# A change to a kernel

A Trainium2 kernel in raw Bass. Each change is traced through the code before it is run; then its result is given, and at the end why.

## The inputs

From the reference program:

~~~python
kernel_name = 'mk_metaformer_d2_conv_nchw256_64aa11'
~~~

The reference program's inputs, by name, type and shape:

~~~text
x: float32 [4, 256, 32, 32]
L0_conv_ln_g: float32 [256]
L0_conv_ln_b: float32 [256]
L0_conv_w_in: float32 [256, 1024]
L0_conv_w_conv: float32 [512, 1, 3, 3]
L0_conv_b_conv: float32 [512]
L0_conv_w_xproj: float32 [4, 48, 512]
L0_conv_w_dt: float32 [4, 512, 16]
L0_conv_b_dt: float32 [4, 512]
L0_conv_A_log: float32 [4, 512, 16]
L0_conv_Ds: float32 [4, 512]
L0_conv_onorm_g: float32 [512]
L0_conv_onorm_b: float32 [512]
L0_conv_w_out: float32 [512, 256]
L0_ffn_Wr: float32 [256, 8]
L0_ffn_br: float32 [8]
L0_ffn_W1: float32 [8, 256, 256]
L0_ffn_b1: float32 [8, 256]
L0_ffn_g1: float32 [8, 256]
L0_ffn_be1: float32 [8, 256]
L0_ffn_m1: float32 [8, 256]
L0_ffn_v1: float32 [8, 256]
L0_ffn_W2: float32 [8, 256, 256]
L0_ffn_b2: float32 [8, 256]
L0_ffn_g2: float32 [8, 256]
L0_ffn_be2: float32 [8, 256]
L0_ffn_m2: float32 [8, 256]
L0_ffn_v2: float32 [8, 256]
L0_ffn_Wo: float32 [8, 256, 256]
L0_ffn_bo: float32 [8, 256]
L1_ffn_router_w: float32 [8, 256]
L1_ffn_w1: float32 [8, 682, 256]
L1_ffn_w2: float32 [8, 256, 682]
L1_ffn_w3: float32 [8, 682, 256]
~~~

## The kernel

This version passes the check below. Parts that the changes do not touch are left out, as marked.

~~~python
import concourse.bass as bass
from concourse import mybir
from contextlib import ExitStack
F32 = mybir.dt.float32
BF16 = mybir.dt.bfloat16
ALU = mybir.AluOpType
ACT = mybir.ActivationFunctionType
AX_X = mybir.AxisListType.X
P = 128
B, C, H, W = 4, 256, 32, 32
L = H * W
DI = 2 * C
DB = DI // P
NST = 16
NE = 8
R = C // 16
def front_stage(nc, x_d, win_d, lng_d, wconv_d, bconv_d, ident_d, xu_d, xc_d, sz_d):
# ... lines 18 to 24 left out
    with ExitStack() as ctx:
        def sb(name, shape, dt=F32):
            return ctx.enter_context(nc.sbuf_tensor("fr_" + name, shape, dt))
        def ps(name, shape):
            return ctx.enter_context(nc.psum_tensor("fr_" + name, shape, F32))
        def sem(name):
            s = ctx.enter_context(nc.semaphore("fr_" + name))
            numbers.append(s.num)
            return s
# ... lines 34 to 46 left out
        ident = sb("ident", [P, P])
# ... lines 48 to 80 left out
        def _(sp):
            for dst, s in ((win, win_d), (lng, lng_d), (wcv, wconv_d), (bcv, bconv_d), (ident, ident_d)):
# ... lines 83 to 249 left out
                    pool.wait_ge(s_xust, 16 * i)
                pool.wait_ge(s_nrm, 2 * i + 1)
                pool.tensor_tensor(xu[:], x[:], u[:], ALU.add).then_inc(s_xu, 1)
            body(0)
            with pool.Fori(1, B) as i:
                body(i)
        @block.vector
        def _(dve):
            dve.sem_inc(s_xi, FREE)
            def centre(i, r, t):
                dve.wait_ge(s_mean, 2 * i + r + 1)
                for c in range(CB):
                    op = dve.tensor_tensor(halves(xm[:, c, :]), halves(t[:, c, :]), stp[:], ALU.subtract)
                op.then_inc(s_xm, 1)
            def rdev(i, r):
                dve.wait_ge(s_sd, 2 * i + r + 1)
                dve.reciprocal(rs[:], sd[:]).then_inc(s_rs, 1)
                dve.wait_ge(s_rs, 2 * i + r + 1)
                for t in range(L // P):
                    op = dve.tensor_scalar(dg[:, t, :], ident[:], rs[:, t:t + 1], None, ALU.mult)
                op.then_inc(s_dg, 1)
            def scale(i, r, t):
                dve.wait_ge(s_rb, 2 * i + r + 1)
                for c in range(CB):
                    op = dve.tensor_tensor(halves(t[:, c, :]), halves(xm[:, c, :]), stp[:], ALU.mult)
                op.then_inc(s_nrm, 1)
            def taps(i, lo, hi):
                for t in range(lo, hi):
                    for k in range(DVB):
                        shifted = xpad[:, PEB + k, t // 3:t // 3 + H, t % 3:t % 3 + W]
                        sums = cacc[:, k, :].rearrange("p (a b) -> p a b", b=W)
                        tap = wcv[:, PEB + k, t:t + 1]
                        if t == 0:
                            if k == 0:
                                dve.wait_ge(s_xi, 2 * DB * i + FREE)
                                dve.wait_ge(s_xc, XC * (i - 1) + FREE)
                            op = dve.tensor_scalar(sums, shifted, tap, None, ALU.mult)
                        else:
                            dve.wait_ge(s_tap, 9 * DVB * (i - 1) + DVB * (t - 1) + k + 1)
                            op = dve.scalar_tensor_tensor(out=sums, in0=shifted, scalar=tap, in1=sums,
                                                          op0=ALU.mult, op1=ALU.add)
                        op.then_inc(s_tap, 1)
            def body(i, front, conv):
                if not front:
                    taps(i, 0, 9)
                    return
                centre(i, 0, x)
                if conv:
                    taps(i, 0, 3)
                rdev(i, 0)
                scale(i, 0, u)
                if conv:
                    taps(i, 3, 4)
                centre(i, 1, u)
                if conv:
                    taps(i, 4, 9)
                rdev(i, 1)
                scale(i, 1, xn)
                dve.wait_ge(s_nrm, 2 * i + 2)
                for c in range(CB):
                    dve.tensor_scalar(xn[:, c, :], xn[:, c, :], lng[:, c, 0:1], lng[:, c, 1:2],
                                      ALU.mult, ALU.add).then_inc(s_xn, 1)
                for v in range(2 * DB):
                    d, h = v // 2, v % 2
                    dve.wait_ge(s_pxi, 2 * DB * i + v + 1)
                    dve.tensor_copy(xpad[:, d, 1 + h * (H // 2):1 + (h + 1) * (H // 2), 1:1 + W],
                                    xip[:].rearrange("p (a b) -> p a b", b=W)).then_inc(s_xi, 1)
            dve.memset(xpad[:], 0.0).then_inc(s_pad, 1)
            dve.wait_ge(s_w, 16 * 5)
            for c in range(PEB):
                for t in range(9):
                    op = dve.tensor_scalar(dconv[:, c, t, :], ident[:], wcv[:, c, t:t + 1], None, ALU.mult)
            op.then_inc(s_dcv, 1)
            dve.wait_ge(s_pad, 1)
            rounds(dve, body)
    return range(min(numbers), max(numbers) + 1)
def scan_stage(nc, xc_d, wx_d, wdt_d, bdt_d, alog_d, ds_d, ident_d, rows_d, turn_d, ysum_d):
    KORDER = (0, 2, 1, 3)
    IMG = 16
    NG = B * IMG
# ... lines 330 to 341 stand in the diff
            return ctx.enter_context(nc.sbuf_tensor("sc_" + name, shape, dt))
        def ps(name, shape):
            return ctx.enter_context(nc.psum_tensor("sc_" + name, shape, F32))
        def sem(name):
            s = ctx.enter_context(nc.semaphore("sc_" + name))
            numbers.append(s.num)
            return s
        src = sb("src", [P, SRC, L])
        yacc = sb("yacc", [P, TB, DI])
        wx = sb("wx", [P, 4, DB, ROWS])
        wdt = sb("wdt", [ROWS, 4, DI])
        bdt = sb("bdt", [P, 4, DB])
        nega = sb("nega", [P, 4, DB, NST])
        ds4 = sb("ds4", [P, DB, 4])
        dsum = sb("dsum", [P, DB])
        skip = sb("skip", [P, DB, P])
# ... lines 358 to 364 stand in the diff
        brow = sb("brow", [P, NV, L])
        crow = sb("crow", [P, CRING, L])
        da = sb("da", [P, DAS, L])
        dbx = sb("dbx", [P, DBXS, L])
        hst = sb("hst", [P, HS, L])
        hc = sb("hc", [P, HCS, L])
        yps = ps("yps", [P, TB, P])
        ring = ps("ring", [P, TILES3, L])
        s_w, s_yst, s_cst, s_aexp = sem("weights_in"), sem("y_stored"), sem("consts"), sem("a_exp")
        s_out, s_back = sem("half_sum_out"), sem("half_sum_turned")
# ... lines 375 to 382 stand in the diff
        s_hv, s_hg = sem("hc_by_vector"), sem("hc_by_gpsimd")
        s_dra, s_drd = sem("drained_by_scalar"), sem("drained_by_vector")
        def info(g):
            return g // IMG, KORDER[g % IMG // DB], g % DB
        def unit(U):
            return U // NST, U % NST
        def is_v(U):
            return U % NST in VN
        def vrank(U):
            return U // NST * NV + sum(n < U % NST for n in VN)
        def grank(U):
            return U // NST * NGN + sum(n < U % NST for n in GN)
        def wait_hc(eng, U):
            if is_v(U):
                eng.wait_ge(s_hv, vrank(U) + 1)
            else:
                eng.wait_ge(s_hg, grank(U) + 1)
        def drained(eng, g):
            b, gs = g // IMG, g % IMG
            if gs < DB:
                eng.wait_ge(s_dra, DB * b + gs + 1)
            else:
                eng.wait_ge(s_drd, (IMG - DB) * b + gs - DB + 1)
        def halves(ap):
            return ap.rearrange("p (h l) -> p h l", h=2)
        events = {}
        def hand_out(key, released_by, count):
            events[key] = (len(events), released_by, count)
        for h in range(2):
            hand_out(("xproj", 0, h), s_xd, h + 1)
        hand_out(("bt", 0), s_bt, 1)
        hand_out(("dt", 0), s_rl, 1)
        hand_out(("ut", 0), s_ut, 1)
        for U in range(-2, NU):
            if U + 2 < NU:
                hand_out(("x", U + 2), s_h, U + 3)
                if is_v(U + 2):
                    hand_out(("h", U + 2), s_hv, vrank(U + 2) + 1)
            g, n = unit(U)
            if U >= 0 and g + 1 < NG:
                if n == DT_AT:
                    hand_out(("dt", g + 1), s_rl, g + 2)
                if n == TURN_AT:
                    hand_out(("ut", g + 1), s_ut, g + 2)
                if g % DB == 2 and g + 2 < NG:
                    kq = g // DB + 1
                    if n in XP_AT:
                        h = XP_AT.index(n)
                        hand_out(("xproj", kq, h), s_xd, 2 * kq + h + 1)
                    if n == BT_AT:
                        hand_out(("bt", kq), s_bt, kq + 1)
        order = list(events)
        def tile(*key):
            return ring[:, events[key][0] % TILES3, :]
        def wait_tile(eng, *key):
            at = events[key][0] - TILES3
            if at >= 0:
                _, released_by, count = events[order[at]]
                eng.wait_ge(released_by, count)
        block = ctx.enter_context(nc.Block())
        @block.sync
        def _(sp):
            for dst, s in ((wx, wx_d), (wdt, wdt_d), (bdt, bdt_d), (nega, alog_d), (ds4, ds_d), (ident, ident_d)):
                sp.dma_start(dst[:], s).then_inc(s_w, 16)
            def source_in(g):
                b, k, c = info(g)
                sp.dma_start(src[:, g % SRC, :], xc_d[b, k % 2, :, c, :]).then_inc(s_src[g % SRC], 16)
            def rows_out(kq):
                sp.wait_ge(s_xd, 2 * kq + 2)
                sp.dma_start(rows_d[kq % 2], xdbl[0:2 * NST, :]).then_inc(s_row, 16)
            def row(kq, r):
                return rows_d[kq % 2, r:r + 1, :].to_broadcast([P, L])
            def b_row(kq, v):
                sp.dma_start(brow[:, v, :], row(kq, VN[v])).then_inc(s_b[v], 16)
            def columns(rows, w):
                return rows.rearrange("(h t w) d -> w h t d", h=H, w=4)[w]
            def store(b):
                for w in range(4):
                    sp.dma_start(columns(ysum_d[b], w), yacc[w * W:(w + 1) * W]).then_inc(s_yst, 16)
            for g in range(SRC):
                source_in(g)
            rows_out(0)
            sp.wait_ge(s_row, 16)
            for v in range(NV):
                b_row(0, v)
            for U in range(NU):
                g, n = unit(U)
                b, k, c = info(g)
                kq, gs = g // DB, g % IMG
                if n == 0 and g >= 1 and g + SRC - 1 < NG:
                    sp.wait_ge(s_dtx, g)
                    sp.wait_ge(s_ns, NST * (g - 1) + 1)
                    if g >= 3 and (g + SRC - 1) % DB == 0:
                        sp.wait_ge(s_xp, 2 * ((g - 1) // DB) + 2)
                    source_in(g + SRC - 1)
                if n == 6 and gs == 0 and b > 0:
                    drained(sp, g - 1)
                    store(b - 1)
                if n == 6 and gs == 2 * DB:
                    drained(sp, g - 1)
                    sp.dma_start(turn_d.rearrange("(t p) d -> p t d", p=P), yacc[:]).then_inc(s_out, 16)
                if n == 10 and gs == 2 * DB:
                    sp.wait_ge(s_out, 16 * (b + 1))
                    for w in range(4):
                        sp.dma_start(yacc[w * W:(w + 1) * W], columns(turn_d, w)).then_inc(s_back, 16)
                if U >= CRING:
                    wait_hc(sp, U - CRING)
                sp.dma_start(crow[:, U % CRING, :], row(kq, NST + n)).then_inc(s_c[U % CRING], 16)
                if c == 2 and n == NST - 1 and kq + 1 < NK:
                    rows_out(kq + 1)
                if c == 3 and n == 0 and kq + 1 < NK:
                    sp.wait_ge(s_row, 16 * (kq + 2))
                done = U - CRING - 1
                if done >= 0 and done // NST % DB == 3 and is_v(done) and done // NST + 1 < NG:
                    sp.wait_ge(s_db, vrank(done) + 1)
                    b_row(done // NST // DB + 1, VN.index(done % NST))
            drained(sp, NG - 1)
            store(B - 1)
            sp.wait_ge(s_yst, 64 * B)
        @block.tensor
        def _(pe):
            def xproj(kq, h):
                _, k, _ = info(DB * kq)
                wait_tile(pe, "xproj", kq, h)
                out = tile("xproj", kq, h)[0:ROWS, 0:L // 2]
                for c in range(DB):
                    i = DB * kq + c
                    pe.wait_ge(s_src[i % SRC], 16 * (i // SRC + 1))
                    mm = pe.matmul(out, wx[:, k, c, :], halves(src[:, i % SRC, :])[:, h, :],
                                   start=(c == 0), stop=(c == DB - 1))
                mm.then_inc(s_xp, 1)
            def turn_b(kq):
                wait_tile(pe, "bt", kq)
                pe.wait_ge(s_xd, 2 * kq + 2)
                out = tile("bt", kq)
                for t in range(TB):
                    mm = pe.transpose(out[:, t * NST:(t + 1) * NST], xdbl[0:NST, t * P:(t + 1) * P],
                                      ident[0:NST, 0:NST])
                mm.then_inc(s_btp, 1)
            def dt_rows(g):
                _, k, c = info(g)
                wait_tile(pe, "dt", g)
                pe.wait_ge(s_xd, 2 * (g // DB) + 2)
                for h in range(2):
                    mm = pe.matmul(halves(tile("dt", g))[:, h, :], wdt[2 * NST:, k, c * P:(c + 1) * P],
                                   halves(xdbl[2 * NST:, :])[:, h, :], start=True, stop=True)
                mm.then_inc(s_dtp, 1)
            def turn_u(g):
                wait_tile(pe, "ut", g)
                pe.wait_ge(s_dtx, g + 1)
                out = tile("ut", g)
                for t in range(TB):
                    mm = pe.transpose(out[:, t * P:(t + 1) * P], dtx[:, g % 2, t * P:(t + 1) * P], ident[:])
# ... lines 536 to 549 stand in the diff
                for t in range(TB):
                    pe.matmul(yps[:, t, :], src[:, g % SRC, t * P:(t + 1) * P], skip[:, c, :],
                              start=(t % 4 == 0), stop=False, skip_group_check=True)
            def nsum(U):
                g, n = unit(U)
                _, k, _ = info(g)
                if n == 0:
                    if g > 0:
                        drained(pe, g - 1)
                    if k == 0:
                        skip_term(g)
                wait_hc(pe, U)
                for t in range(TB):
                    mm = pe.matmul(yps[:, t, :], hc[:, U % HCS, t * P:(t + 1) * P], ident[:],
                                   start=(n == 0 and k != 0 and t % 4 == 0), stop=(n == NST - 1),
                                   is_transpose=True, skip_group_check=True)
                mm.then_inc(s_ns, 1)
            pe.wait_ge(s_w, 16 * 6)
            xproj(0, 0)
            xproj(0, 1)
            turn_b(0)
            dt_rows(0)
            turn_u(0)
            pe.wait_ge(s_cst, 3)
            for U in range(-2, NU + 2):
                g, n = unit(U)
                if U + 2 < NU and not is_v(U + 2):
                    inputs(U + 2)
                if U >= 2:
                    nsum(U - 2)
                if U >= 0 and g + 1 < NG:
                    if n == DT_AT:
                        dt_rows(g + 1)
                    if n == TURN_AT:
                        turn_u(g + 1)
                    if g % DB == 2 and g + 2 < NG:
                        if n in XP_AT:
                            xproj(g // DB + 1, XP_AT.index(n))
                        if n == BT_AT:
                            turn_b(g // DB + 1)
        @block.scalar
        def _(act):
            act.preload_act_table_set("natural_log_exp_and_others")
            act.wait_ge(s_w, 16 * 6)
            act.activation(nega[:], nega[:], ACT.Exp).then_inc(s_aexp, 1)
            def xdbl_copy(kq, h):
                act.wait_ge(s_xp, 2 * kq + h + 1)
                if kq > 0:
                    act.wait_ge(s_dtp, DB * kq)
                    act.wait_ge(s_row, 16 * kq)
                    act.wait_ge(s_btp, kq)
                act.activation(halves(xdbl[:])[:, h, :], tile("xproj", kq, h)[0:ROWS, 0:L // 2],
                               ACT.Copy).then_inc(s_xd, 1)
# ... lines 603 to 621 stand in the diff
                a, r, pre = dtx[:, g % 2, :], dt[:, g % 2, :], tile("dt", g)
                act.wait_ge(s_dtp, g + 1)
                if g >= 2:
                    act.wait_ge(s_db, NV * (g - 1))
                    act.wait_ge(s_utp, g - 1)
                    act.wait_ge(s_da, NST * (g - 1))
                act.activation(a, pre, ACT.Abs, bias=bias).then_inc(s_ab, 1)
                act.activation(r, pre, ACT.Relu, bias=bias).then_inc(s_rl, 1)
                act.wait_ge(s_ab, g + 1)
                act.activation(a, a, ACT.Exp, scale=-1.0).then_inc(s_e, 1)
                act.wait_ge(s_e, g + 1)
                act.activation(a, a, ACT.Ln, bias=1.0).then_inc(s_ln, 1)
# ... lines 634 to 640 stand in the diff
                _, k, c = info(g)
                act.wait_ge(s_dt, g + 1)
                if is_v(U):
                    wait_tile(act, "x", U)
                    out = tile("x", U)
                else:
                    r = grank(U)
                    if r >= DAS:
                        q, m = divmod(r - DAS, NGN)
                        act.wait_ge(s_h, NST * q + GN[m] + 1)
                    out = da[:, r % DAS, :]
                act.activation(out, dt[:, g % 2, :], ACT.Exp, scale=nega[:, k, c, n:n + 1]).then_inc(s_da, 1)
            def drain(g):
                b, _, c = info(g)
                if b > 0 and c == 0:
                    act.wait_ge(s_yst, 64 * b)
                act.wait_ge(s_ns, NST * (g + 1))
                act.activation(yacc[:, :, c * P:(c + 1) * P], yps[:], ACT.Copy).then_inc(s_dra, 1)
            xdbl_copy(0, 0)
# ... lines 660 to 672 stand in the diff
                b, k, c = info(g)
                if n == 2 and g > 0 and (g - 1) % IMG < DB:
                    drain(g - 1)
                if g + 1 < NG:
                    if n == DT_AT + 1:
                        softplus(g + 1)
                    if n == TURN_AT + 1:
                        ut_copy(g + 1)
                    if c == 2 and g + 2 < NG:
                        if n - 1 in XP_AT:
# ... lines 683 to 696 stand in the diff
                pool.wait_ge(s_ln, g + 1)
                pool.wait_ge(s_rl, g + 1)
                d, x = dt[:, g % 2, :], dtx[:, g % 2, :]
                pool.tensor_tensor(d, d, x, ALU.add).then_inc(s_dt, 1)
                pool.wait_ge(s_dt, g + 1)
                pool.wait_ge(s_src[g % SRC], 16 * (g // SRC + 1))
                pool.tensor_tensor(x, d, src[:, g % SRC, :], ALU.mult).then_inc(s_dtx, 1)
            def inputs(U):
                g, n = unit(U)
                v = VN.index(n)
                r = vrank(U)
                pool.wait_ge(s_dtx, g + 1)
                pool.wait_ge(s_b[v], 16 * (g // DB + 1))
                if r >= DBXS:
                    q, m = divmod(r - DBXS, NV)
                    pool.wait_ge(s_h, NST * q + VN[m] + 1)
                pool.tensor_tensor(dbx[:, r % DBXS, :], dtx[:, g % 2, :], brow[:, v, :], ALU.mult).then_inc(s_db, 1)
            def outputs(U):
                pool.wait_ge(s_h, U + 1)
                pool.wait_ge(s_c[U % CRING], 16 * (U // CRING + 1))
                if U >= HCS:
                    pool.wait_ge(s_ns, U - HCS + 1)
                pool.tensor_tensor(hc[:, U % HCS, :], hst[:, grank(U) % HS, :], crow[:, U % CRING, :],
                                   ALU.mult).then_inc(s_hg, 1)
            deltas(0)
            for U in range(-2, NU + 1):
                if 0 <= U + 2 < NU and is_v(U + 2):
                    inputs(U + 2)
                if U >= 1 and not is_v(U - 1):
                    outputs(U - 1)
                g, n = unit(U)
                if U >= 0 and g + 1 < NG and n == DELTA_AT:
                    deltas(g + 1)
        @block.vector
        def _(dve):
            dve.wait_ge(s_w, 16 * 6)
            dve.tensor_reduce(dsum[:], ds4[:], AX_X, ALU.add).then_inc(s_cst, 1)
            dve.wait_ge(s_aexp, 1)
            dve.tensor_scalar(nega[:], nega[:], -1.0, None, ALU.mult).then_inc(s_cst, 1)
            dve.wait_ge(s_cst, 1)
            for c in range(DB):
                op = dve.tensor_scalar(skip[:, c, :], ident[:], dsum[:, c:c + 1], None, ALU.mult)
            op.then_inc(s_cst, 1)
            def scan(U):
                g, n = unit(U)
                _, k, _ = info(g)
                def ordered(ap):
                    return ap if k < 2 else ap[:, ::-1]
                dve.wait_ge(s_da, U + 1)
                if is_v(U):
                    r = vrank(U)
                    dve.wait_ge(s_db, r + 1)
                    wait_tile(dve, "h", U)
                    out, decay, inputs = tile("h", U), tile("x", U), dbx[:, r % DBXS, :]
                else:
                    r = grank(U)
                    dve.wait_ge(s_fl, r + 1)
                    if r >= HS:
                        dve.wait_ge(s_hg, r - HS + 1)
                    out, decay, inputs = hst[:, r % HS, :], da[:, r % DAS, :], tile("x", U)
                dve.tensor_tensor_scan(ordered(out), ordered(decay), ordered(inputs), 0.0,
                                       ALU.mult, ALU.add).then_inc(s_h, 1)
            def outputs(U):
                dve.wait_ge(s_h, U + 1)
                dve.wait_ge(s_c[U % CRING], 16 * (U // CRING + 1))
                if U >= HCS:
                    dve.wait_ge(s_ns, U - HCS + 1)
                dve.tensor_tensor(hc[:, U % HCS, :], tile("h", U), crow[:, U % CRING, :], ALU.mult).then_inc(s_hv, 1)
            def drain(g):
                b, _, c = info(g)
                gs = g % IMG
                dve.wait_ge(s_ns, NST * (g + 1))
                if gs < 2 * DB:
                    dve.wait_ge(s_dra, DB * b + c + 1)
                elif gs < 3 * DB:
                    dve.wait_ge(s_back, 64 * (b + 1))
                else:
                    drained(dve, g - DB)
                out = yacc[:, :, c * P:(c + 1) * P]
                dve.tensor_tensor(out, yps[:], out, ALU.add).then_inc(s_drd, 1)
            for U in range(NU):
                g, n = unit(U)
                scan(U)
                if U > 0 and is_v(U - 1):
# ... lines 781 to 783 left out
            if is_v(NU - 1):
                outputs(NU - 1)
            drain(NG - 1)
    return range(min(numbers), max(numbers) + 1)
def mix_stage(nc, ysum_d, sz_d, xu_d, on_d, wout_d, ident, wr_d, br_d, x1, tn, w0, w0t):
    CB = C // P
    TB = L // P
    FREE = 4
    VT = 2 * DB
    with ExitStack() as ctx:
        def sb(name, shape, dt=F32):
            return ctx.enter_context(nc.sbuf_tensor("mx_" + name, shape, dt))
        def ps(name, shape):
            return ctx.enter_context(nc.psum_tensor("mx_" + name, shape, F32))
        def sem(name):
            return ctx.enter_context(nc.semaphore("mx_" + name))
# ... lines 800 to 868 left out
        def _(pe):
            def turns(i):
                for v in range(VT):
# ... lines 872 to 874 left out
                    for t in range(TB // 2):
                        mm = pe.transpose(tps[:, v % 2, t * P:(t + 1) * P],
                                          y[:, h * (TB // 2) + t, c * P:(c + 1) * P], ident[:])
# ... lines 878 to 927 left out
            for t in range(TB):
                mm = pe.transpose(tps[0:NE, t // 4, t % 4 * P:(t % 4 + 1) * P], w0[:, t, :], ident[:])
            mm.then_inc(s_wt, 1)
        @block.scalar
        def _(act):
            def body(i, gate, token):
                if gate:
# ... lines 935 to 938 left out
                    for v in range(VT):
                        c = v % DB
                        act.wait_ge(s_yt, VT * i + v + 1)
                        act.activation(part(ya, v), tps[:, v % 2, :], ACT.Identity, scale=ong[:, c, 0:1],
# ... lines 943 to 969 left out
        def _(dve):
# ... lines 971 to 996 left out
            def rdev(i):
# ... lines 998 to 1000 left out
                for t in range(TB):
                    op = dve.tensor_scalar(dgb[:, t, :], ident[:], rs[:, 1, t:t + 1], None, ALU.mult)
# ... lines 1003 to 1046 left out
def soft_stage(nc, w1_d, w2_d, wo_d, bn_d, bo_d, ident, tn, x1, w0, w0t, cleared_d):
# ... lines 1048 to 1055 left out
    with ExitStack() as ctx:
        def sb(name, shape, dt=F32):
            return ctx.enter_context(nc.sbuf_tensor("so_" + name, shape, dt))
        def ps(name, shape):
            return ctx.enter_context(nc.psum_tensor("so_" + name, shape, F32))
        def sem(name):
            return ctx.enter_context(nc.semaphore("so_" + name))
# ... lines 1063 to 1105 left out
        def _(pe):
# ... lines 1107 to 1142 left out
            def turn(i, last=False):
# ... lines 1144 to 1148 left out
                for t in range(NB):
                    for c in range(CB):
                        mm = pe.transpose(tp[:, c, t * P:(t + 1) * P], acc[:, t, c * P:(c + 1) * P], ident[:])
# ... lines 1152 to 1185 left out
        def _(act):
# ... lines 1187 to 1198 left out
            def relu1(s, e):
                act.wait_ge(s_pb, 2 * s + 2)
                for o in range(CB):
# ... lines 1202 to 1205 left out
                    for out in (h1f[:, o, :], h1[:, e % 2, 0, o, :]):
                        op = act.activation(out, ap[:, o, :], ACT.Relu, scale=bns[:, 0, col:col + 1],
                                            bias=bnt[:, 0, col:col + 1])
                    op.then_inc(s_h1, 1)
            def relu2(s, e):
                act.wait_ge(s_py, 2 * s + 2)
                for o in range(CB):
                    col = e * CB + o
                    act.wait_ge(s_pb, 2 * s + o + 1 + 4)
                    act.activation(h2[:, e % 2, o, :], bp[:, o, :], ACT.Relu, scale=bns[:, 1, col:col + 1],
# ... lines 1216 to 1311 left out
def dct_stage(nc, dct_d, rw_d, lower_d, ident, x1, tokens, gates, ranks):
    CB = C // P
    TB = L // P
    FREE = 4
    with ExitStack() as ctx:
        def sb(name, shape, dt=F32):
            return ctx.enter_context(nc.sbuf_tensor("dc_" + name, shape, dt))
        def ps(name, shape):
            return ctx.enter_context(nc.psum_tensor("dc_" + name, shape, F32))
        def sem(name):
            return ctx.enter_context(nc.semaphore("dc_" + name))
# ... lines 1323 to 1368 left out
        def _(pe):
# ... lines 1370 to 1388 left out
            def turn(i):
                pe.wait_ge(s_v, i + 1)
                for u in range(4):
# ... lines 1392 to 1395 left out
                    for t in (2 * u, 2 * u + 1):
                        for c in range(CB):
                            col = (t % 2) * C + c * P
                            mm = pe.transpose(outp[:, u % 2, col:col + P], v[:, c, t * P:(t + 1) * P], ident[:])
# ... lines 1400 to 1419 left out
            def turn_tokens(i, after_turn):
                for u in range(4):
# ... lines 1422 to 1425 left out
                    for t in (2 * u, 2 * u + 1):
                        for c in range(CB):
                            col = (t % 2) * C + c * P
                            mm = pe.transpose(outp[:, u % 2, col:col + P], tnb[:, c, t * P:(t + 1) * P], ident[:])
# ... lines 1430 to 1492 left out
        def _(dve):
# ... lines 1494 to 1499 left out
            def rdev(i, r):
# ... lines 1501 to 1503 left out
                for t in range(TB):
                    op = dve.tensor_scalar(dg[:, r, t, :], ident[:], rs[:, r, t:t + 1], None, ALU.mult)
# ... lines 1506 to 1575 left out
TILES = TOP * B * L // SLOT_TILE + NE
def dispatch_stage(nc, table_d, upper_d, tokens, gates, ranks, slots, weight_rows, gsel, sorted_d):
    TB, FULL = TOKEN_BLOCKS, B * L // SLOT_TILE
    with ExitStack() as ctx:
        def sb(name, shape, dt=F32):
            return ctx.enter_context(nc.sbuf_tensor("di_" + name, shape, dt))
        def ps(name, shape):
            return ctx.enter_context(nc.psum_tensor("di_" + name, shape, F32))
        def sem(name):
            return ctx.enter_context(nc.semaphore("di_" + name))
        table = sb("table", [P, FULL + TILES + 1])
# ... lines 1587 to 1603 left out
        before = ps("before", [P, TB, NE])
        count = ps("count", [P, TB, NE])
        s_t, s_ones, s_pass, s_d, s_g = [sem(n) for n in ("table_in", "ones", "passed_on", "slot_step", "gate_step")]
        s_pe, s_row, s_idx = sem("counted"), sem("row"), sem("index")
# ... lines 1608 to 1615 left out
        def _(sp):
            sp.dma_start(table[:], table_d).then_inc(s_t, 16)
# ... lines 1618 to 1627 left out
        def _(act):
            def body(r, first):
                for k in range(2):
                    if not first:
                        act.wait_ge(s_sc[k], 32 * r)
                    act.activation(row[k][:], tokens[:, bass.ds(2 * r + k, 1), :].rearrange("p t c -> p (t c)"),
                                   ACT.Copy).then_inc(s_row, 1)
            rounds(act, body)
        @block.gpsimd
        def _(pool):
            pool.memset(ones[:], 1.0).then_inc(s_ones, 1)
            pool.wait_ge(s_d, SLOTS_DONE)
            def body(r, first):
                for k in range(2):
# ... lines 1642 to 1645 left out
                    pool.wait_ge(s_row, 2 * r + k + 1)
# ... lines 1647 to 1656 left out
        def _(dve):
# ... lines 1658 to 1662 left out
            starts = spread(table[:, 0:FULL], 1, [P, NE, FULL])
            numbers = spread(table[:, FULL:FULL + TILES], 2, [P, TILES, NE])
# ... lines 1665 to 1700 left out
            dve.tensor_scalar(weight_rows[:], owner[:], table[:, FULL + TILES:], None, ALU.add).then_inc(s_g, 1)
            dve.wait_ge(s_g, 5)
def moe_stage(nc, w13_d, w2_d, sorted_d, ident, weight_rows, y_d):
# ... lines 1704 to 1715 left out
    with ExitStack() as ctx:
        def sb(name, shape, dt=F32):
            return ctx.enter_context(nc.sbuf_tensor("mo_" + name, shape, dt))
        def ps(name, shape):
            return ctx.enter_context(nc.psum_tensor("mo_" + name, shape, F32))
        def sem(name):
            return ctx.enter_context(nc.semaphore("mo_" + name))
# ... lines 1723 to 1799 left out
        def _(pe):
            def turn(t, j, r):
                pe.wait_ge(s_xr[j], 16 * r + 16)
                wait(pe, s_xlo, t)
                for c in range(CB):
                    for h in range(NB):
                        mm = pe.transpose(tp[:, c, h * P:(h + 1) * P], xr[j][:, h, c * P:(c + 1) * P], ident[:])
# ... lines 1807 to 1915 left out
def combine_stage(nc, ident, x1, slots, gsel, y_d, out_d):
# ... lines 1917 to 1919 left out
    with ExitStack() as ctx:
        def sb(name, shape, dt=F32):
            return ctx.enter_context(nc.sbuf_tensor("co_" + name, shape, dt))
        def sem(name):
            return ctx.enter_context(nc.semaphore("co_" + name))
# ... lines 1925 to 1930 left out
        s_pass, s_idx, s_a0, s_acc, s_tp, s_xo = [sem(n) for n in ("passed_on", "index", "first", "sum", "turned", "result")]
# ... lines 1932 to 1969 left out
        def _(pe):
            def body(i, half, r):
                for j in range(RING):
# ... lines 1973 to 1975 left out
                    for c in range(CB):
                        mm = pe.transpose(tp[:, j % 2, c, 0:P], acc[j % 2][:, c * P:(c + 1) * P], ident[:])
# ... lines 1978 to 1980 left out
        def _(act):
            def body(i, half, r):
                for j in range(RING):
# ... lines 1984 to 1987 left out
                    act.activation(acc0[j % 2][:], y[j][0][:], ACT.Copy,
                                   scale=gsel[:, 0, bass.ds(t, 1)]).then_inc(s_a0, 1)
# ... lines 1990 to 2008 left out
def whole_program(nc, a, out_d):
# ... lines 2010 to 2014 left out
    rows_d = nc.dram_tensor("scratch_rows", [2, 2 * NST, L], F32, kind="Internal").ap()
# ... lines 2016 to 2023 left out
    with ExitStack() as ctx:
        def sb(name, shape, dt=F32, within=ctx):
            return within.enter_context(nc.sbuf_tensor("keep_" + name, shape, dt))
        T = B * L
        ident = sb("identity", [P, P])
        x1 = sb("residual", [P, C // P, T])
        s_ident = ctx.enter_context(nc.semaphore("identity_in"))
        with nc.Block() as block:
            @block.sync
            def _(sp):
                sp.dma_start(ident[:], a["identity"]).then_inc(s_ident, 16)
# ... lines 2035 to 2038 left out
        with ExitStack() as layer0:
# ... lines 2040 to 2042 left out
            mix_stage(nc, ysum_d, sz_d, xu_d, a["onorm"], a["w_out"], ident, a["Wr"], a["br"], x1, tn, w0, w0t)
            soft_stage(nc, a["W1"], a["W2"], a["Wo"], a["bn"], a["bo"], ident, tn, x1, w0, w0t, sorted_d)
# ... lines 2045 to 2047 left out
        with ExitStack() as routing:
# ... lines 2049 to 2051 left out
            dct_stage(nc, a["dct"], a["router_w"], a["lower"], ident, x1, tokens, gates, ranks)
            dispatch_stage(nc, a["routing_table"], a["upper"], tokens, gates, ranks, slots, weight_rows, gsel, sorted_d)
        moe_stage(nc, a["w13"], a["w2"], sorted_d, ident, weight_rows, y_d)
        combine_stage(nc, ident, x1, slots, gsel, y_d, out_d)
# ... lines 2056 to 2063 left out
def scan_layout(w_xproj, w_dt, b_dt, A_log, Ds):
    import numpy as np
    t = w_xproj.reshape(4, R + 2 * NST, DB, P).transpose(3, 0, 2, 1)
    wx = np.concatenate([t[..., R:], t[..., :R]], -1)
    wdt = np.zeros((2 * NST + R, 4, DI), np.float32)
    wdt[2 * NST:] = w_dt.transpose(2, 0, 1)
    bdt = b_dt.reshape(4, DB, P).transpose(2, 0, 1)
    alog = A_log.reshape(4, DB, P, NST).transpose(2, 0, 1, 3)
# ... lines 2072 to 2143 left out
~~~

## The check

Each version is built for the chip and then run in the instruction-level simulator with its race detector on. The run must end, and the outputs must be finite and agree with the reference within bounds. A version can fail by a data race, a semaphore race, a deadlock, NaN or inf, wrong values, a read of memory that it has not written, or a refusal by the build. The simulator fills memory that was never written with NaN and refuses most reads of bytes that still belong to an earlier tile. The race detector takes semaphore waits and drains, with what follows from them, as order. Queue order serves between TensorE's matmuls and transposes, except in the row-tile case below; on another engine it does not order a compute instruction's write after an earlier compute instruction's read, whatever the distance. It also counts as data races, when nothing orders them, two engines on one PSUM bank and 32-partition quadrant, reads included; two matmuls from different row tiles of one tiling mode into one bank and quadrant; and two Pool instructions in which different Q7 cores both read or both write the same 16 partitions, the cores being counted from each operand's start partition. A wait on an engine's compute instruction covers its earlier compute instructions. Most reads of SBUF or PSUM bytes last written under another tensor's name are refused, padding included.

## Change 1, to the kernel above

~~~diff
--- before.py
+++ after.py
@@ -330,12 +330,12 @@
     NK = NG // DB
     NU = NG * NST
     TB = L // P
-    VN = (2, 5, 7, 10, 13, 15)
+    VN = (0, 2, 4, 6, 8, 10, 12, 14, 15)
     GN = tuple(n for n in range(NST) if n not in VN)
     NV, NGN = len(VN), len(GN)
     CRING, SRC, DAS, DBXS, HS, HCS, TILES3 = 4, 6, 2, 2, 3, 4, 3
     ROWS = 2 * NST + R
-    DT_AT, DELTA_AT, TURN_AT, XP_AT, BT_AT, TAB_AT, TAB_SPAN = 1, 5, 9, (3, 6), 12, 3, 25
+    DT_AT, DELTA_AT, TURN_AT, XP_AT, BT_AT = 1, 5, 9, (3, 6), 12
     with ExitStack() as ctx:
         numbers = []
         def sb(name, shape, dt=F32):
@@ -358,7 +358,7 @@
         ident = sb("ident", [P, P])
         xdbl = sb("xdbl", [ROWS, L])
         bt = sb("bt", [P, 2, TB, NST])
-        table = sb("table", [P, NGN, TB, P])
+        scaled = sb("scaled", [P, 2, TB, P])
         dt = sb("dt", [P, 2, L])
         dtx = sb("dtx", [P, 2, L])
         ut = sb("ut", [P, 2, TB, P])
@@ -375,8 +375,8 @@
         s_src = [sem(f"src_in{i}") for i in range(SRC)]
         s_b = [sem(f"b_row_in{i}") for i in range(NV)]
         s_c = [sem(f"c_row_in{i}") for i in range(CRING)]
-        s_xp, s_xd, s_row, s_btp, s_bt, s_tab = (sem("xproj"), sem("xdbl"), sem("rows_stored"), sem("b_turn_psum"),
-                                                 sem("b_turned"), sem("tables"))
+        s_xp, s_xd, s_row, s_btp, s_bt, s_us = (sem("xproj"), sem("xdbl"), sem("rows_stored"), sem("b_turn_psum"),
+                                                 sem("b_turned"), sem("u_scaled"))
         s_dtp, s_ab, s_rl, s_e, s_ln = sem("dt_pre"), sem("dt_abs"), sem("dt_relu"), sem("dt_exp"), sem("dt_ln")
         s_dt, s_dtx, s_utp, s_ut = sem("dt"), sem("dtx"), sem("u_turn_psum"), sem("u_turned")
         s_da, s_db, s_fl, s_h, s_ns = sem("da"), sem("dbx_by_gpsimd"), sem("dbx_by_tensor"), sem("scanned"), sem("nsum")
@@ -536,14 +536,12 @@
                 mm.then_inc(s_utp, 1)
             def inputs(U):
                 g, n = unit(U)
-                r = GN.index(n)
-                pe.wait_ge(s_ut, g + 1)
-                pe.wait_ge(s_tab, g // DB * NGN + r + 1)
+                r = grank(U)
+                pe.wait_ge(s_us, r + 1)
                 wait_tile(pe, "x", U)
                 out = tile("x", U)
                 for t in range(TB):
-                    mm = pe.matmul(out[:, t * P:(t + 1) * P], ut[:, g % 2, t, :], table[:, r, t, :],
-                                   start=True, stop=True)
+                    mm = pe.transpose(out[:, t * P:(t + 1) * P], scaled[:, r % 2, t, :], ident[:])
                 mm.then_inc(s_fl, 1)
             def skip_term(g):
                 _, _, c = info(g)
@@ -603,19 +601,20 @@
             def bt_copy(kq):
                 act.wait_ge(s_btp, kq + 1)
                 if kq >= 2:
-                    act.wait_ge(s_tab, NGN * (kq - 1))
+                    act.wait_ge(s_us, NGN * DB * (kq - 1))
                 act.activation(bt[:, kq % 2].rearrange("p t n -> p (t n)"), tile("bt", kq)[:, 0:TB * NST],
                                ACT.Copy).then_inc(s_bt, 1)
-            def table_op(kq, o):
-                r, t = o // TB, o % TB
-                n = GN[r]
-                if t == 0:
-                    act.wait_ge(s_bt, kq + 1)
-                    if kq > 0:
-                        act.wait_ge(s_fl, grank((DB * kq - 1) * NST + n) + 1)
-                op = act.activation(table[:, r, t, :], ident[:], ACT.Identity, scale=bt[:, kq % 2, t, n:n + 1])
-                if t == TB - 1:
-                    op.then_inc(s_tab, 1)
+            def scale(U):
+                g, n = unit(U)
+                r = grank(U)
+                act.wait_ge(s_ut, g + 1)
+                act.wait_ge(s_bt, g // DB + 1)
+                if r >= 2:
+                    act.wait_ge(s_fl, r - 1)
+                for t in range(TB):
+                    op = act.activation(scaled[:, r % 2, t, :], ut[:, g % 2, t, :], ACT.Identity,
+                                        scale=bt[:, g // DB % 2, t, n:n + 1])
+                op.then_inc(s_us, 1)
             def softplus(g):
                 _, k, c = info(g)
                 bias = bdt[:, k, c:c + 1]
@@ -634,7 +633,7 @@
             def ut_copy(g):
                 act.wait_ge(s_utp, g + 1)
                 if g >= 2:
-                    act.wait_ge(s_fl, NGN * (g - 1))
+                    act.wait_ge(s_us, NGN * (g - 1))
                 act.activation(ut[:, g % 2].rearrange("p t d -> p (t d)"), tile("ut", g), ACT.Copy).then_inc(s_ut, 1)
             def decay(U):
                 g, n = unit(U)
@@ -660,13 +659,13 @@
             xdbl_copy(0, 1)
             bt_copy(0)
             softplus(0)
-            for o in range(4 * TB):
-                table_op(0, o)
             act.wait_ge(s_cst, 2)
             ut_copy(0)
             for U in range(-2, NU):
                 if U + 2 < NU:
                     decay(U + 2)
+                if U + 3 < NU and not is_v(U + 3):
+                    scale(U + 3)
                 if U < 0:
                     continue
                 g, n = unit(U)
@@ -683,14 +682,6 @@
                             xdbl_copy(g // DB + 1, XP_AT.index(n - 1))
                         if n == BT_AT + 1:
                             bt_copy(g // DB + 1)
-                if U < NGN - 4:
-                    for o in range((4 + U) * TB, (5 + U) * TB):
-                        table_op(0, o)
-                if U >= 3 * NST:
-                    kq, step = divmod(U + NST - TAB_AT, DB * NST)
-                    if kq < NK and step < TAB_SPAN:
-                        for o in range(step * NGN * TB // TAB_SPAN, (step + 1) * NGN * TB // TAB_SPAN):
-                            table_op(kq, o)
         @block.gpsimd
         def _(pool):
             def deltas(g):
~~~

### Trace

Step 1. The diff, hunk by hunk.
- Constants: `VN` grows from 6 to 9 members, (0,2,4,6,8,10,12,14,15). `GN` becomes (1,3,5,7,9,11,13), so NV=9 and NGN=7. `TAB_AT` and `TAB_SPAN` go.
- SBUF: `table` is replaced by `scaled` [P,2,TB,P]. `brow`, sized by NV, grows.
- Semaphores: `s_tab` becomes `s_us`, and `s_b` gets 9 members.
- PE `inputs`: a matmul against `table` becomes a transpose of `scaled`, into tile ("x",U).
- ACT: `bt_copy` waits on `s_us`, `table_op` becomes `scale(U)`, and `ut_copy` waits on `s_us`.
- ACT loop: the prefill and the later table blocks go, and `scale(U + 3)` comes after `decay(U + 2)`.
- Through `VN`, the order of `events` over the three PSUM ring tiles also changes.

Step 2. Space. Per partition, `table` was 10*8*128*4 = 40960 bytes and `scaled` is 2*8*128*4 = 8192. `brow` grows by 3*4096 = 12288. The sum falls. Three more semaphores are used; the total cannot be formed from the printed lines, but the growth is small.

Step 3. Is the new arithmetic the same? Formerly the result was ut.T @ diag(B), which is ut[l,d]*B[l] turned to [d,l]. Now `scale=bt[:, g // DB % 2, t, n:n + 1]` multiplies each token row, and `pe.transpose(..., scaled[:, r % 2, t, :], ident[:])` turns it. The values agree. The operands are fp32 in SBUF with an fp32 PSUM output, which is legal. `scaled` is written whole under its own name before `s_us` rises.

Step 4. `scaled` reuse. U=1 has r=0 and no reuse wait. U=5 has r=2 and waits `s_fl >= 1`, which is inputs(1). U=17 has r=7 and waits `s_fl >= 6`, covering ranks 0..5, so slot 1 (rank 5) is free. PE waits `s_us >= r + 1`; that increment sits on the last of eight ACT instructions, and a wait on it covers the earlier ones.

Step 5. Removed waits. `table_op` took `s_bt` and `s_fl`; `scale` takes `s_bt`, `s_ut` and `s_fl`. PE no longer reads `ut`, so `ut_copy(g)` needs only the scales of group g-2: `s_us >= 7*(g-1)` covers ranks of groups 0..g-2. `bt_copy(2)` waits `s_us >= 28`, the scales of groups 0..3, the last readers of bt slot 0. For g=1, scale(17) runs at ACT step 14, after `ut_copy(1)` at step 10. These hold.

Step 6. Does the ring order stay free of cycles? Tile index i waits for release of index i-3. ("x",U) is released by `s_h`, meaning scan(U). ("h",U) is released by `s_hv`, meaning the vector engine's outputs(U). The vector loop calls `scan(U)` first and only then `if U > 0 and is_v(U - 1):`, so at scan(U) the product for U-1 has not yet been issued. A tile ("h",U) must therefore never reuse ("h",U-1). The body of that `if` is left out. The visible guard, together with `if is_v(NU - 1): outputs(NU - 1)` after the loop, fixes its lag of one unit.

Step 7. First trips. Indices 0..4 are xproj, xproj, bt, dt, ut. Then x0=5, h0=6, x1=7, x2=8, h2=9, x3=10, dt=11, x4=12, h4=13. h0 waits on index 3 (`s_rl`), h2 on h0's 6 (outputs(0), issued after scan(1), before scan(2)), h4 on x3's 10. x4 waits on h2, released after scan(3), before scan(4) needs it. No cycle.

Step 8. Adjacent vector units are new: 14, 15 and the next group's 0. In group 0 there is no bt event, so the order is x14, h14, x15, h15, x16, h16. h15 waits on x14, x16 on h14 (outputs(14), after scan(15)), h16 on x15. This is live, since scan(15) needs nothing from outputs(14).

Step 9. Group 2 satisfies `g % DB == 2 and g + 2 < NG`. At U=44, n=12=`BT_AT`: `hand_out` gives x46, h46, then ("bt",1). At U=45 it gives x47, h47. Units 46 and 47 have n=14 and n=15, both in `VN`. Indices: 5 initial, 50 for units 0..31, 15 x and 8 h for units 32..46, and 8 others (dt and ut for three groups, two xproj). That is 86 entries, so h46=85, bt=86, x47=87, h47=88.

Step 10. h47 at 88 reuses index 85, which is h46. In scan(47), `wait_tile(dve, "h", U)` becomes `wait_ge(s_hv, vrank(46) + 1)`. vrank(46) = 2*9+7 = 25, so the wait is for 26. The products issued by then run through unit 44, vrank 24, leaving `s_hv` at 25. The 26th increment is outputs(46), reached only in iteration 47 after scan(47). `s_hv` is incremented nowhere else in the printed code. The vector queue waits on its own later instruction.

Step 11. Could the old `VN` meet this? It was (2,5,7,10,13,15) with no adjacent pair, so ("h",U) never had ("h",U-1) three back. The bt event between 14 and 15 is what puts h14 exactly three before h15.

Step 12. Remaining places before unit 47. With the xproj events, x5, xproj, x6, h6, x7, x8, h8, xproj, x9: h8 waits on h6, whose product comes after scan(7), and x9 waits on x8's scan, which needs nothing from PE's later steps. x7 waits on `s_xd`, given at ACT step 4, before PE step 5. `dbx` slots: inputs(16) on Pool waits for scan(14), which is live. No earlier failure appears.

Step 13. Weighing. The value and reuse paths of `scaled` close. The self-wait at unit 47 is certain on every schedule and comes in the third group, before any output of the scan is complete. The forecast is a deadlock on the vector queue, with PE, ACT, Pool and SP stopping behind it.

Verdict before the run: it deadlocks (chance of passing: 3 in 100).

### Result

The version deadlocked.

~~~text
DeadlockException: Deadlock detected!
simulate(): machine quiescent with 43 timeline(s) still parked — deadlock:
  core 0 I-1386: parked on SemWait { wait: SyncWait { sync_type: semaphore, id: 173, ant_name: Some("sc_hc_by_vector"), wait_mode: sem_ge_imm, wait_value: Some(26), wait_reg: None }, receive_overhead_ns: 0 }
  core 0 I-19566: parked on SemWait { wait: SyncWait { sync_type: semaphore, id: 171, ant_name: Some("sc_scanned"), wait_mode: sem_ge_imm, wait_value: Some(49), wait_reg: None }, receive_overhead_ns: 8 }
  core 0 I-28386: parked on SemWait { wait: SyncWait { sync_type: semaphore, id: 171, ant_name: Some("sc_scanned"), wait_mode: sem_ge_imm, wait_value: Some(48), wait_reg: None }, receive_overhead_ns: 35 }
  core 0 I-32940: parked on SemWait { wait: SyncWait { sync_type: semaphore, id: 173, ant_name: Some("sc_hc_by_vector"), wait_mode: sem_ge_imm, wait_value: Some(26), wait_reg: None }, receive_overhead_ns: 7 }
  core 0 I-4628: parked on SemWait { wait: SyncWait { sync_type: semaphore, id: 173, ant_name: Some("sc_hc_by_vector"), wait_mode: sem_ge_imm, wait_value: Some(27), wait_reg: None }, receive_overhead_ns: 29 }
[cut]
~~~

## Trying a fix

Step 10 found this: `sc_hc_by_vector` parked at 26 is scan(47)'s wait for outputs(46), and the `sc_scanned` waits for 48 and 49 queue behind it. The message is cut. The `bt` event must leave the gap between h46 and x47; `BT_AT` alone places it.

~~~diff
--- before.py
+++ after.py
@@ -336,5 +336,5 @@
     CRING, SRC, DAS, DBXS, HS, HCS, TILES3 = 4, 6, 2, 2, 3, 4, 3
     ROWS = 2 * NST + R
-    DT_AT, DELTA_AT, TURN_AT, XP_AT, BT_AT = 1, 5, 9, (3, 6), 12
+    DT_AT, DELTA_AT, TURN_AT, XP_AT, BT_AT = 1, 5, 9, (3, 6), 11
     with ExitStack() as ctx:
         numbers = []
~~~

The order becomes x45, bt, x46, h46, x47, h47: h47 reuses x46, h46 reuses x45, and x47 reuses bt, copied at ACT step 44 before decay(47). The events at 1, 3, 6 and 9 leave no vector unit waiting on its own later product. The second projection copy still precedes the turn. No space or count changes. The left-out drain placement in the vector loop and unseen later races are the remaining risk. Chance of passing: 87 in 100.

The patched version passed the check.

The run confirms that with `BT_AT` at 11 the ring order is live to the end and that the `scaled` and transpose path gives values within bounds; the patched version was not run on a chip. The patch cures the fault: ("h",47) now takes the tile of ("x",46). It gives up no part of the change and adds no wait; the turn of B merely comes one unit earlier. The printed code shows no other place to mend.

## Why change 1 failed

A wait must not stand ahead of the increment that it needs on one in-order queue. Here a vector unit's h tile must not lie exactly `TILES3` entries after that of the unit before it, because the loop runs `scan(U)` before the product of U-1. The rule comes from the code, and a chip would hang too. Before the change the same ring lines were safe because `VN` had no neighbouring units.

The trace in hindsight. The forecast of a deadlock was right. Steps 9 and 10 decided it, and both hold when recounted. Steps 6 and 10 rest partly on the left-out body of `if U > 0 and is_v(U - 1):`; the visible guard and the product after the loop imply the lag, and the parked wait supports it. The stop at unit 47 also bears out the claim in step 12 of no earlier stall. The deadlocked run could not confirm the values of the new transpose path; the patched version passed with that path in place, which supports steps 3 to 5.

To carry over. When a change reassigns work units among engines that share a ring handed out in a fixed order, list the ring indices around each adjacent pair and each occasional extra entry. Check that no wait needs an increment issued later on the same queue, directly or through a wait on another engine.
